# A change to a kernel

A Trainium2 kernel in Tile. Each change is traced through the code before it is run; then its result is given, and at the end why.

## The inputs

From the reference program:

~~~python
kernel_name = 'mk_macaron_d2_jaxref_r8_38b5b1'
~~~

The reference program's inputs, by name, type and shape:

~~~text
L0_attn_x: float32 [8, 256, 128]
L0_attn_w_q: float32 [128, 128]
L0_attn_w_k: float32 [128, 128]
L0_attn_w_v: float32 [128, 128]
L0_attn_w_o: float32 [128, 128]
L0_ffn_W_in: float32 [128, 128]
L0_ffn_in_norm_w: float32 [128]
L0_ffn_Wr: float32 [8, 128]
L0_ffn_expert_bias: float32 [8]
L0_ffn_Wg: float32 [8, 512, 128]
L0_ffn_Wu: float32 [8, 512, 128]
L0_ffn_Wd: float32 [8, 128, 512]
L0_ffn_enorm_w: float32 [8, 128]
L0_ffn_out_norm_w: float32 [128]
L0_ffn_W_out: float32 [128, 128]
L1_attn_W_uv: float32 [128, 256]
L1_attn_W_o: float32 [128, 128]
L1_attn_rpe_in_w: float32 [1, 32]
L1_attn_rpe_hid_w: float32 [3, 32, 32]
L1_attn_rpe_ln_g: float32 [3, 32]
L1_attn_rpe_ln_b: float32 [3, 32]
L1_attn_rpe_out_w: float32 [32, 128]
L1_attn_decay_gamma: float32 [128]
L1_ffn_W_r: float32 [128, 128]
L1_ffn_W_k: float32 [128, 128]
L1_ffn_W_v: float32 [128, 128]
L1_ffn_mu_r: float32 [128]
L1_ffn_mu_k: float32 [128]
~~~

## The kernel

This version passes the check below. Parts that the changes do not touch are left out, as marked.

~~~python
from contextlib import ExitStack
from functools import partial
import concourse.bass as bass
import concourse.tile as tile
from concourse import mybir
from concourse.bass import ts
from concourse.masks import make_identity
from concourse._compat import with_exitstack
F32 = mybir.dt.float32
AF = mybir.ActivationFunctionType
ALU = mybir.AluOpType
AX = mybir.AxisListType
PSUM = bass.MemoryType.PSUM
P = 128
B, S, D = 8, 256, 128
NCH = 4
TPC = 4
CT = TPC * P
H, HD = 16, 8
E, DFF = 8, 512
NFC = DFF // P
FEAT, LAYERS = 32, 3
RMS_EPS = 1.1920928955078125e-07
LN_EPS = 1e-05
GAMMA_LOW = 0.99
BIG = 1e30
I32 = mybir.dt.int32
NTOK = B * S
ROW = D + 1
TT = 256
# ... lines 31 to 34 left out
EARLY = (0, 2), (2, 2), (4, 4), (8, 4), (12, 4)
LATE = (0, 4), (4, 4), (8, 4), (12, 2), (14, 2)
WALL = 3 * DFF + D
@with_exitstack
def macaron_kernel(ctx: ExitStack, tc: tile.TileContext, a: dict, out: bass.AP):
    nc = tc.nc
    const = ctx.enter_context(tc.tile_pool(name="const", bufs=1))
    resid = ctx.enter_context(tc.tile_pool(name="resid", bufs=1))
    norm = ctx.enter_context(tc.tile_pool(name="norm", bufs=2))
    small = ctx.enter_context(tc.tile_pool(name="small", bufs=4))
    xntp = ctx.enter_context(tc.tile_pool(name="xntp", bufs=4))
    banks = ctx.enter_context(ExitStack())
    psum = banks.enter_context(tc.tile_pool(name="psum", bufs=1, space=PSUM))
    turn = {"bank": 0, "pair": 0, "side": ("sa",)}
    def bank(name, tag=None):
        if tag is None or tag == "side":
            tags = ("sa", "sb", "px", "py", "pz") if tag is None else turn["side"]
            tag = tags[turn["bank"] % len(tags)]
            turn["bank"] += 1
        if tag[0] == "p":
            return bank_pair(name, tag)[:, 0, :]
        return psum.tile([P, 512], F32, tag=tag, name=name)
# ... lines 57 to 60 left out
        return psum.tile([P, 2, 512], F32, tag=tag, name=name)
    ident = const.tile([P, P], F32, tag="ident", name="ident")
# ... lines 63 to 65 left out
    mhalf = const.tile([P, 1], F32, tag="mhalf", name="mhalf")
# ... lines 67 to 71 left out
    xs = [resid.tile([P, TPC, D], F32, tag=f"x{c}", name=f"x{c}") for c in range(NCH)]
    def load_x(c):
        nc.sync.dma_start(xs[c], x_src[:, ts(c, TPC), :])
    def pack(name, widths, rows=P):
        t = const.tile([rows, sum(widths)], F32, tag=name, name=name)
        nc.sync.dma_start(t, a[name])
        cuts, o = [], 0
        for w in widths:
            cuts.append(t[:, o : o + w])
            o += w
        return cuts
    load_x(0)
    win, wr_t, inw, eb, tri, slot, base, order, tokid = pack(
        "pack1", [D, E, 1, E, P, 2, E, E, NCH * TPC * 2]
    )
    tokid = tokid.rearrange("p (t k) -> p t k", k=2).bitcast(I32)
    for c in range(1, NCH):
        load_x(c)
    ones = const.tile([P, P], F32, tag="ones", name="ones")
    nc.vector.memset(ones, 1.0)
    zero = const.tile([P, 2 * ROW], F32, tag="zero", name="zero")
    nc.vector.memset(zero, 0.0)
    warm = const.tile([P, 1], F32, tag="warm", name="warm")
# ... lines 95 to 102 stand in the diff
    rpe_hid, rpe_out = pack("pack4", [LAYERS * FEAT, D], rows=FEAT)
    rpe_hid = rpe_hid.rearrange("p (l f) -> p l f", l=LAYERS)
    wq_t, wk_t, wv_t, wo_t, decay, dft, idft, rw_r, rw_k, rw_v, mu_r, mu_k, w_uv, w_go = pack(
        "pack5", [D, D, D, D, D, 2 * 512, 4 * S, D, D, D, 1, 1, 2 * D, D]
    )
    dft = dft.rearrange("p (i f) -> p i f", i=2)
# ... lines 109 to 111 left out
    def fold_mu():
        for dst, src in ((om_r, mu_r), (om_k, mu_k)):
            nc.vector.tensor_scalar(dst, src, -1.0, 1.0, ALU.mult, ALU.add)
    def power_of(out, base, exponent):
        tc.keep_in_program_order(nc.gpsimd.tensor_tensor(out, base, exponent, ALU.pow))
    def bc_last(ap, n):
        return ap.unsqueeze(len(ap.shape)).to_broadcast([*ap.shape, n])
    def inv_rms(src, dst, name, eps=rms_eps):
        n = src.shape[1]
        sq = norm.tile([P, n, D], F32, tag="sq", name=f"sq_{name}")
        nc.scalar.activation(sq, src, AF.Square)
# ... lines 123 to 128 stand in the diff
    def filter_pieces():
        st = {}
        def first():
            st["h"] = rpe.tile([P, 2, FEAT], F32, tag="h", name="rpe_h0")
            for i in range(2):
                nc.scalar.activation(st["h"][:, i, :], rpe_in, AF.Silu, scale=idx_col[:, i : i + 1])
        def normed(l):
            h = st["h"]
            bs = rpe.tile([P, 2, 6], F32, tag="st", name=f"rpe_st{l}")
            mv = rpe.tile([P, 2, 2], F32, tag="mv", name=f"rpe_mv{l}")
            for i in range(2):
                nc.vector.bn_stats(bs[:, i, :], h[:, i, :])
            for i in range(2):
                nc.vector.bn_aggr(mv[:, i, :], bs[:, i, :])
            rs = rpe.tile([P, 2], F32, tag="rs", name=f"rpe_rs{l}")
            nc.vector.tensor_scalar(rs, mv[:, :, 1], LN_EPS, None, ALU.add)
            power_of(rs, rs, mhalf.to_broadcast([P, 2]))
            st["mv"], st["rs"] = mv, rs
        def scaled(l):
            h, mv, rs = st["h"], st["mv"], st["rs"]
            hn = rpe.tile([P, 2, FEAT], F32, tag="hn", name=f"rpe_hn{l}")
            for i in range(2):
                nc.vector.tensor_scalar(
                    hn[:, i, :], h[:, i, :], mv[:, i, 0:1], rs[:, i : i + 1], ALU.subtract, ALU.mult
                )
            row = [P, 2, FEAT]
            nc.vector.tensor_mul(hn, hn, rpe_g[:, l : l + 1, :].to_broadcast(row))
            nc.vector.tensor_add(hn, hn, rpe_b[:, l : l + 1, :].to_broadcast(row))
            st["hn"] = hn
        def turned(name):
            src = st["hn"]
            pt = bank(f"prpe_{name}", "sa")[0:FEAT, 0:S]
# ... lines 161 to 171 left out
        def last():
            pp = bank("prt", "sa")[:, 0 : 2 * D].rearrange("p (i d) -> p i d", i=2)
# ... lines 174 to 176 left out
        pieces = [first]
# ... lines 178 to 185 left out
    def decay_pieces():
        st = {}
        def base_():
            st["lg"] = rpe.tile([P, D], F32, tag="lg", name="lg")
            nc.scalar.activation(st["lg"], decay, AF.Tanh, scale=0.5)
            half = 0.5 * (1.0 - GAMMA_LOW)
            nc.vector.tensor_scalar(st["lg"], st["lg"], half, GAMMA_LOW + half, ALU.mult, ALU.add)
# ... lines 193 to 218 left out
    wout_o = const.tile([P, D], F32, tag="wout_o", name="wout_o")
# ... lines 220 to 231 left out
    def dispatch(f, i, parts, mp):
        t0, nt = parts[i]
        n = f"f{f}_{i}"
        st = {}
        x = xs[t0 // TPC][:, t0 % TPC : t0 % TPC + nt, :]
        hrow = hrows[t0 // TPC][:, t0 % TPC : t0 % TPC + nt]
        slots = slice(t0, t0 + nt)
        def turned():
            pt = bank(f"pxt_{n}", "sa")
            for t in range(nt):
                nc.tensor.transpose(pt[:, ts(t, P)], x[:, t, :], ident)
            st["xt"] = xntp.tile([P, CT], F32, tag="xnt", name=f"xnt_{n}")
            nc.scalar.copy(st["xt"][:, 0 : nt * P], pt[:, 0 : nt * P])
            st["u"] = mp.tile([P, TPC, D + E], F32, tag="u", name=f"u_{n}")[:, 0:nt]
            st["ss"] = small.tile([P, nt], F32, tag="ss", name=f"ss_{n}")
        def measured():
            bs = small.tile([P, nt, 6], F32, tag="ast", name=f"ast_{n}")
            mv = small.tile([P, nt, 2], F32, tag="amv", name=f"amv_{n}")
# ... lines 250 to 255 left out
        def product(i):
            if 2 * i >= nt:
                return
            pp = bank(f"pin_{n}_{i}", "sa" if f else None)[:, 0 : 2 * (D + E)]
            pp = pp.rearrange("p (j d) -> p j d", j=2)
            for j in range(2):
                nc.tensor.matmul(
                    pp[:, j, :], st["xt"][:, ts(2 * i + j, P)], win_r, start=True, stop=True
                )
            u = st["u"][:, 2 * i : 2 * i + 2]
            nc.scalar.copy(u, pp)
            sq = norm.tile([P, 2, D], F32, tag="sq", name=f"sqin_{n}_{i}")
            for j in range(2):
                t = 2 * i + j
                nc.scalar.activation(
                    sq[:, j], u[:, j, 0:D], AF.Square, accum_out=st["ss"][:, t : t + 1]
                )
        def normed():
            ri = small.tile([P, nt], F32, tag="ri", name=f"ri_{n}")
            nc.vector.scalar_tensor_tensor(ri, st["ss"], 1.0 / D, st["z"], ALU.mult, ALU.add)
            if f == 0:
                nc.scalar.activation(ri, ri, AF.Sqrt)
                nc.vector.reciprocal(ri, ri)
# ... lines 279 to 289 stand in the diff
                st["lb"] = small.tile(sh, F32, tag="lb", name=f"lb_{n}")
                nc.vector.tensor_add(st["lb"], st["lg"], eb.unsqueeze(1).to_broadcast(sh))
                st["one"] = small.tile([P, nt, 2, E], F32, tag="one", name=f"one_{n}")
            lb, one = st["lb"], st["one"]
            mx = small.tile([P, nt], F32, tag=f"mx{k}", name=f"mx{k}_{n}")
            nc.vector.tensor_reduce(mx, lb, AX.X, ALU.max)
            eq = small.tile(sh, F32, tag=f"eq{k}", name=f"eq{k}_{n}")
            nc.vector.tensor_tensor(eq, lb, bc_last(mx, E), ALU.is_equal)
            nc.vector.tensor_mul(eq, eq, order.unsqueeze(1).to_broadcast(sh))
            nc.vector.tensor_reduce(mx, eq, AX.X, ALU.max)
            nc.vector.tensor_tensor(one[:, :, k, :], eq, bc_last(mx, E), ALU.is_equal)
            if k == 0:
                nc.vector.scalar_tensor_tensor(lb, one[:, :, 0, :], -BIG, lb, ALU.mult, ALU.add)
            else:
                st["mask"] = small.tile(sh, F32, tag="mask", name=f"mask_{n}")
                nc.vector.tensor_add(st["mask"], one[:, :, 0, :], one[:, :, 1, :])
        def places():
            sh, sh2 = [P, nt, E], [P, nt, 2, E]
            one, mask = st["one"], st["mask"]
            pr = bank(f"prank_{n}", "sa" if f else "sb")[:, 0 : nt * E].rearrange("p (t e) -> p t e", t=nt)
# ... lines 310 to 324 left out
            both = small.tile(sh2, F32, tag="both", name=f"both_{n}")
            nc.vector.tensor_mul(both, st["lg"].unsqueeze(2).to_broadcast(sh2), one)
            nc.vector.tensor_reduce(lsel[:, slots, :], both, AX.X, ALU.add)
            at = small.tile(sh, F32, tag="at_row", name=f"at_row_{n}")
            nc.vector.tensor_add(at, pr, base.unsqueeze(1).to_broadcast(sh))
            nc.vector.tensor_mul(both, at.unsqueeze(2).to_broadcast(sh2), one)
            pos = small.tile([P, nt, 2], F32, tag="pos", name=f"pos_{n}")
            nc.vector.tensor_reduce(pos, both, AX.X, ALU.add)
            st["posi"] = small.tile([P, nt, 2], I32, tag="posi", name=f"posi_{n}")
            nc.vector.tensor_copy(st["posi"], pos)
        def rows(ts_=range(nt)):
            for t in ts_:
                for k in range(2):
                    ins = nc.gpsimd.indirect_dma_start(
                        out=hs,
                        out_offset=bass.IndirectOffsetOnAxis(ap=st["posi"][:, t, k : k + 1], axis=0),
                        in_=hrow[:, t, k, :],
                        in_offset=None,
                    )
                    tc.declare_no_dep(ins.ins, group=f"hs{f}", reason="rows of their own")
# ... lines 345 to 351 stand in the diff
        pc = bank(f"pcnt_{f}", "sb")[:, 0:E]
        nc.tensor.matmul(pc, ones, macc[:, len(parts), :], start=True, stop=True)
        cnt = t_([P, E], "cnt")
        nc.vector.tensor_copy(cnt, pc)
        first = t_([P, E], "first", I32)
        nc.vector.tensor_tensor(first, pc, base, ALU.add)
        zeros(f, first)
        over = t_([P, E, E], "over")
        nc.vector.tensor_tensor(over, bc_last(cnt, E), thr, ALU.is_gt)
        nt = t_([P, E], "nt")
        nc.vector.tensor_reduce(nt, over, AX.X, ALU.add)
        nc.vector.tensor_mul(over, nt.unsqueeze(1).to_broadcast([P, E, E]), upto)
        cum = t_([P, E], "cum")
        nc.vector.tensor_reduce(cum, over, AX.X, ALU.add)
        sh = [P, NT, E]
        le = t_(sh, "le")
        nc.vector.tensor_tensor(le, cum.unsqueeze(1).to_broadcast(sh), tof, ALU.is_le)
        et = t_([P, NT], "et")
        nc.vector.tensor_reduce(et, le, AX.X, ALU.add)
        nc.vector.tensor_mul(le, le, nt.unsqueeze(1).to_broadcast(sh))
# ... lines 372 to 407 left out
        g = mp.tile([P, NCH * TPC, 2], F32, tag="gates", name=f"gates_{f}", bufs=1)
# ... lines 409 to 416 left out
    def experts(f, tab, far, y2, mp, pieces):
# ... lines 418 to 429 left out
        def turn_rows(t):
            n = f"f{f}_{t}"
            pt = bank(f"pht_{n}", "sa")[:, 0:TT]
            for s in range(2):
                nc.tensor.transpose(pt[:, ts(s, P)], hst[t][:, s, 0:D], ident)
            ht[t] = mp.tile([P, TT], F32, tag="ht", name=f"ht_{n}", bufs=2)
            nc.vector.tensor_scalar(ht[t], pt, inw, None, ALU.mult)
# ... lines 437 to 453 left out
        def down(t):
# ... lines 455 to 466 left out
            sq = mp.tile([P, 2, D], F32, tag="ysq", name=f"ysq_{n}", bufs=2)
# ... lines 468 to 475 left out
            for s in range(2):
                ins = nc.gpsimd.indirect_dma_start(
# ... lines 478 to 481 left out
                    bounds_check=2 * NTOK - 1,
                    oob_is_err=False,
                )
                tc.declare_no_dep(ins.ins, group=f"y2{f}", reason="rows of their own")
                tc.add_to_no_dep_group(f"y2{f}", ins.ins)
# ... lines 487 to 489 left out
        turn_rows(0)
        for t in range(NT):
            sg = gate(t)
            if t + 1 < NT:
                turn_rows(t + 1)
            up(t, sg)
            if t < len(pieces):
                pieces[t]()
            if t > 0:
                down(t - 1)
            if t + 3 < NT:
# ... lines 501 to 561 stand in the diff
        n = len(chunks[0])
        for s in range(lag * (len(chunks) - 1) + n):
            for c, stages in enumerate(chunks):
                if 0 <= s - lag * c < n:
                    stages[s - lag * c]()
    def run_experts(f, parts, y2, gp, pieces):
        with tc.tile_pool(name=f"moe{f}", bufs=2, reuse_waits="tile") as mp:
            tab, far = table(f, parts, gp)
            gates = weigh_up(f, gp) if f else None
            experts(f, tab, far, y2, mp, pieces)
        return gates or weigh_up(f, gp)
    def heads(hp):
        qks = [hp.tile([P, 2, 4, CT], F32, tag=f"qk{i}", name=f"qk{i}") for i in range(2)]
        qs, ks = [t[:, 0] for t in qks], [t[:, 1] for t in qks]
        vs = [hp.tile([P, TPC, H, 32], F32, tag=f"v{i}", name=f"v{i}") for i in range(2)]
        ms = [hp.tile([P, 2, H, 32], F32, tag=f"m{i}", name=f"m{i}") for i in range(2)]
        def constant_pieces():
            def lanes(t):
                tc.keep_in_program_order(nc.gpsimd.memset(t, 0.0))
                for gp in range(2):
                    col = (HD + 1) * gp + HD
                    ones_col = t[:, :, ts(gp, H // 2), col : col + 1]
# ... lines 584 to 586 left out
            def ones_row(t):
                row = onehot.unsqueeze(2).to_broadcast([P, 4, CT])
                tc.keep_in_program_order(nc.gpsimd.tensor_copy(t, row))
            return (
                [partial(lanes, t) for t in vs]
                + [partial(clear, t) for t in (*ms, *qs)]
                + [partial(ones_row, t) for t in ks]
            )
# ... lines 595 to 648 stand in the diff
                        for g2 in range(2):
                            nc.tensor.transpose(pt[:, ts(2 * i + g2, P)], osbs[b][:, g2, ts(i, P)], ident)
                    pt = pt.rearrange("p (n e) -> p n e", e=32)
                    pt = pt[:, :, 0 : 2 * (HD + 1)].rearrange("p n (k d) -> p n k d", k=2)
                    ccs[b] = a2.tile([P, H, 2, HD], F32, tag="cc", name=f"cc_{b}")
                    rc = small.tile([P, H, 2], F32, tag="rc", name=f"rc_{b}")
                    nc.vector.reciprocal(rc, pt[:, :, :, HD])
                    nc.vector.tensor_mul(ccs[b], pt[:, :, :, 0:HD], bc_last(rc, HD))
                def turn_heads(b):
                    pc = bank(f"pcc_{b}", "sa")[:, 0:S]
                    for i in range(2):
                        rows = ccs[b][:, ts(i, H // 2)].rearrange("p n k d -> p (n k d)")
                        nc.tensor.transpose(pc[:, ts(i, P)], rows, ident)
                    cts[b] = a2.tile([P, S], F32, tag="ct", name=f"ct_{b}")
                    nc.scalar.copy(cts[b], pc)
                def out_heads(b):
                    pp = bank(f"pwo_{b}", "sa")[:, 0:S].rearrange("p (i d) -> p i d", i=2)
                    for i in range(2):
                        nc.tensor.matmul(pp[:, i, :], cts[b][:, ts(i, P)], wo_t, start=True, stop=True)
                    x = xs[b // 2][:, (b % 2) * 2 : (b % 2) * 2 + 2, :]
                    nc.vector.tensor_add(x, pp, x)
# ... lines 670 to 674 left out
                def scores(s, jp):
                    b, g, c, col = place(s)
# ... lines 677 to 687 left out
                def weights(s, jp):
                    b, g, c, col = place(s)
# ... lines 690 to 705 left out
                def top(s, jp, sc):
                    b, g, _, _ = place(s)
# ... lines 708 to 710 left out
                def turn_top(s):
                    b, g, c, col = place(s)
                    pt = bank_pair(f"pmt_{s}", "py")[:, 0, 0:S]
# ... lines 714 to 721 left out
                    tops[s] = qa
                def power(s, jp, sc):
                    es = a2.tile([P, 2, 2, S], F32, tag="es", name=f"es_{s}_{jp}", bufs=4)
                    nc.scalar.activation(es, sc, AF.Exp, scale=scale)
                    ess[s, jp] = es
                def average(s):
                    b, g, c, _ = place(s)
                    if g == 0:
                        average.po = bank(f"po_{b}", "sb").rearrange("p (g s) -> p g s", g=2)
                    po = average.po[:, g // 2, :]
                    for i in range(2):
                        for j in range(4):
                            nc.tensor.matmul(
                                po[32 * j : 32 * j + 32, :],
                                vs[c][:, (b % 2) * 2 + i, (g % 2) * (H // 2) + (g // 2) * 4 + j, :],
                                ess[s, j // 2][:, j % 2, i, :],
                                start=(g % 2 == 0 and i == 0),
                                stop=(g % 2 == 1 and i == 1),
                            )
                    if g == 3:
                        osbs[b] = a2.tile([P, 2, S], F32, tag="osb", name=f"osb_{b}")
# ... lines 743 to 749 stand in the diff
                    o = 8 * c
# ... lines 751 to 803 stand in the diff
                    step()
# ... lines 805 to 810 stand in the diff
                    new, old, older = s < last, 1 <= s <= last, 2 <= s <= last + 1
                    two = []
                    if older:
                        two.append(weights(s - 2, 1))
                    if new:
                        two.append(scores(s, 0))
                    side_by_side(*two)
                    if older:
                        power(s - 2, 1, two[0][0])
                    if old:
                        turn_top(s - 1)
                    for step in first[s]:
                        step()
                    if new:
                        top(s, 0, two[-1][0])
                    two = []
                    if old:
                        two.append(weights(s - 1, 0))
                    if new:
                        two.append(scores(s, 1))
                    side_by_side(*two)
# ... lines 832 to 840 left out
    def tail(gates, y2):
        with (
            tc.tile_pool(name="work", bufs=1, reuse_waits="tile") as wp,
            tc.tile_pool(name="banks", bufs=1, space=PSUM, reuse_waits="tile") as bp,
        ):
            def work(c, tag, name, shape=(P, TPC, D)):
                return wp.tile(list(shape), F32, tag=f"{tag}{c}", name=f"{name}_{c}")
            def half(c, tag, name):
# ... lines 849 to 851 left out
            def normed(c, n):
                st = {}
                def sums():
                    x = xs[c]
                    bs = small.tile([P, TPC, 6], F32, tag="ast", name=f"bs_{n}_{c}")
                    mv = small.tile([P, TPC, 2], F32, tag="amv", name=f"mv_{n}_{c}")
# ... lines 858 to 861 left out
                    rs = small.tile([P, TPC], F32, tag="ars", name=f"rs_{n}_{c}")
# ... lines 863 to 865 left out
                def rows():
                    off = small.tile([P, TPC], F32, tag="off", name=f"off_{n}_{c}")
# ... lines 868 to 871 left out
                    for t in range(TPC):
                        nc.scalar.activation(
# ... lines 874 to 876 left out
                            bias=off[:, t : t + 1],
                            scale=st["rs"][:, t : t + 1],
                        )
                def turned():
                    st["pt"] = half(c, "a", f"pt_{n}")
                    for t in range(TPC):
                        nc.tensor.transpose(st["pt"][:, ts(t, P)], st["xn"][:, t, :], ident)
# ... lines 884 to 887 left out
            def channel_mix(c, n):
                st, steps = normed(c, n)
                def mixed():
                    pt = st["pt"].rearrange("p (b s) -> p b s", b=2)
# ... lines 892 to 912 left out
                def values():
                    st["pv"] = tokens(half(c, "b", f"pkv_{n}"))
                    project(st["pv"], st["ka"], rw_v)
                def update():
                    th, x = st["th"], xs[c]
                    nc.vector.scalar_tensor_tensor(th, th, 1.0, st["pv"], ALU.add, ALU.mult)
                    nc.vector.scalar_tensor_tensor(x, th, 0.25, x, ALU.mult, ALU.add)
                return [*steps, mixed, keys, receptance, values, update]
            def gated_conv(c):
# ... lines 922 to 926 left out
                def values():
                    pv = tokens(half(c, "b", "pgv"))
                    project(pv, st["xt"], w_uv[:, D : 2 * D])
                    st["v"] = work(c, "D", "gv", seqs)
                    nc.scalar.activation(
                        st["v"].rearrange("p i b d -> p b i d"),
                        pv.rearrange("p (b i) d -> p b i d", b=2),
                        AF.Silu,
                    )
                def gates():
                    pu = half(c, "a", "pgu")
                    nc.tensor.matmul(pu, w_uv[:, 0:D], st["xt"], start=True, stop=True)
# ... lines 939 to 963 left out
                def back():
# ... lines 965 to 978 left out
                def update():
# ... lines 980 to 982 left out
                return [
# ... lines 984 to 992 left out
                    back,
                    gated,
                    update,
                ]
            def store(c):
                nc.sync.dma_start(out_dst[:, ts(c, TPC), :], xs[c])
            rest = [combine(1, c, gates, y2, wp, partial(work, c), partial(half, c)) for c in range(NCH)]
            for c in range(NCH):
                rest[c][0]()
            stagger(
                [
                    [
                        *rest[c][1:],
                        *channel_mix(c, "m0"),
                        *gated_conv(c),
                        *channel_mix(c, "m1"),
                        partial(store, c),
                    ]
                    for c in range(NCH)
# ... lines 1012 to 1028 stand in the diff
        with tc.tile_pool(name="rows0", bufs=2) as gp:
            stagger([dispatch(0, i, EARLY, gp) for i in range(len(EARLY))], 4)
            decays = decay_pieces()
            decays[0]()
            early = filter_pieces()
            with tc.tile_pool(name="heads", bufs=1, reuse_waits="tile") as hp:
                constant_pieces, attention = heads(hp)
                idle = [fold_out, fold_mu, *constant_pieces()]
                idle += [lambda: None] * (len(early) - len(idle))
                gates = run_experts(0, EARLY, y2s[0], gp, [both(*two) for two in zip(early, idle)])
                mixed = combined(0, gates, y2s[0], gp)
                attention(mixed, [dispatch(1, i, LATE, gp) for i in range(len(LATE))], decays[1:])
            gates = run_experts(1, LATE, y2s[1], gp, [])
            banks.close()
            tail(gates, y2s[1])
def _constants():
    import numpy as np
    t = np.arange(S)[:, None]
    angle = np.pi * ((2 * np.arange(S)[None, :] + 1) * t % 1024) / 512.0
# ... lines 1048 to 1062 left out
    onehot = np.zeros((P, 1))
    onehot[HD::32] = 1.0
    return {
        "tri": p < p.T,
        "slot": np.concatenate([p, p + P], axis=1),
        "base": np.tile(REGION * e + 1, (P, 1)),
        "order": np.tile(E - e, (P, 1)),
        "tokid": tokid.view(np.float32),
        "tabc": np.tile(table, (P, 1)),
        "dft": dft.reshape(2, P, 512).transpose(1, 0, 2).reshape(P, -1),
# ... lines 1073 to 1078 stand in the diff
    import concourse.bacc as bacc
    from concourse.bass_utils import run_bass_kernel_spmd
    i = {k: np.asarray(v) for k, v in inputs.items()}
    wd = i["L0_ffn_Wd"].reshape(E, D, NFC, P)
    c = _constants()
    def heads(w):
        return w.reshape(4, 4, HD, D).transpose(3, 1, 0, 2).reshape(D, D)
    def rows(v):
# ... lines 1087 to 1089 left out
    def col(v):
        return v.reshape(P, 1)
    laid = {
        "x": i["L0_attn_x"],
        "pack1": side_by_side(
            i["L0_ffn_W_in"],
            i["L0_ffn_Wr"].T,
            col(i["L0_ffn_in_norm_w"]),
            rows(i["L0_ffn_expert_bias"]),
            c["tri"],
            c["slot"],
            c["base"],
            c["order"],
            c["tokid"],
        ),
        "pack2": c["tabc"].astype(np.float32),
# ... lines 1106 to 1111 stand in the diff
            col(i["L0_ffn_out_norm_w"]),
            i["L0_ffn_W_out"].T,
        ),
        "pack4": side_by_side(
            i["L1_attn_rpe_hid_w"].transpose(1, 0, 2).reshape(FEAT, -1), i["L1_attn_rpe_out_w"]
        ),
        "pack5": side_by_side(
            heads(i["L0_attn_w_q"]),
            heads(i["L0_attn_w_k"]),
            i["L0_attn_w_v"].reshape(2, 2, 4, HD, D).transpose(4, 1, 0, 2, 3).reshape(D, D),
            i["L0_attn_w_o"].reshape(D, 2, 2, 4, HD).transpose(1, 3, 2, 4, 0).reshape(D, D),
            rows(i["L1_attn_decay_gamma"]),
# ... lines 1124 to 1128 left out
            col(i["L1_ffn_mu_r"]),
            col(i["L1_ffn_mu_k"]),
# ... lines 1131 to 1155 left out
~~~

## The check

Each version is built for the chip and then run in the instruction-level simulator with its race detector on. The run must end, and the outputs must be finite and agree with the reference within bounds. A version can fail by a data race, a semaphore race, a deadlock, NaN or inf, wrong values, a read of memory that it has not written, or a refusal by the build. The simulator fills memory that was never written with NaN and refuses most reads of bytes that still belong to an earlier tile. Tile gives a tile its slot at its first write; tiles of one tag take their slots in the order in which the code first writes them, while other ready work may be reordered; a deadlock over slots is found when the kernel is built.

## Change 1, to the kernel above

~~~diff
--- before.py
+++ after.py
@@ -95,8 +95,8 @@
     nc.scalar.activation(warm, rms_eps, AF.Sqrt)
     hs = tc.dram_tile([HS_ROWS, ROW], F32, name="hs")
     (tabc,) = pack("pack2", [2 * E * E + 2 * NT * E + NT])
-    idx_col, onehot, rpe_in, rpe_g, rpe_b, onw, wout_t = pack(
-        "pack3", [2, 1, FEAT, LAYERS * FEAT, LAYERS * FEAT, 1, D]
+    idx_col, onehot, lanes8, rpe_in, rpe_g, rpe_b, onw, wout_t = pack(
+        "pack3", [2, 1, 1, FEAT, LAYERS * FEAT, LAYERS * FEAT, 1, D]
     )
     rpe_g = rpe_g.rearrange("p (l f) -> p l f", l=LAYERS)
     rpe_b = rpe_b.rearrange("p (l f) -> p l f", l=LAYERS)
@@ -123,6 +123,11 @@
         nc.vector.tensor_reduce(dst, sq, AX.X, ALU.add)
         nc.scalar.activation(dst, dst, AF.Sqrt, bias=eps, scale=1.0 / D)
         nc.vector.reciprocal(dst, dst)
+    def both(*pieces):
+        def run():
+            for piece in pieces:
+                piece()
+        return run
     tf = const.tile([P, 4, D], F32, tag="tf", name="tf")
     filt = const.tile([P, 2, D], F32, tag="filt", name="filt")
     rpe = ctx.enter_context(tc.tile_pool(name="rpe", bufs=2))
@@ -279,11 +284,14 @@
                 nc.vector.tensor_copy(hrow[:, :, :, D].bitcast(I32), tokid[:, slots])
             else:
                 power_of(ri, ri, mhalf.to_broadcast([P, nt]))
+            st["ri"] = ri
+        def logits():
             st["lg"] = small.tile([P, nt, E], F32, tag="lg", name=f"lg_{n}")
-            nc.vector.tensor_mul(st["lg"], st["u"][:, :, D : D + E], bc_last(ri, E))
-            for t in range(nt):
+            nc.vector.tensor_mul(st["lg"], st["u"][:, :, D : D + E], bc_last(st["ri"], E))
+        def scaled(ts_=range(nt)):
+            for t in ts_:
                 u = st["u"][:, t, 0:D].unsqueeze(1).to_broadcast([P, 2, D])
-                nc.scalar.activation(hrow[:, t, :, 0:D], u, AF.Copy, scale=ri[:, t : t + 1])
+                nc.scalar.activation(hrow[:, t, :, 0:D], u, AF.Copy, scale=st["ri"][:, t : t + 1])
         def choice(k):
             sh = [P, nt, E]
             if k == 0:
@@ -345,7 +353,9 @@
                     tc.add_to_no_dep_group(f"hs{f}", ins.ins)
                     tc.keep_in_program_order(ins)
         halves, choices = ([partial(p, i) for i in range(2)] for p in (product, choice))
-        return turned, *halves, measured, normed, *choices, places, rows
+        if f == 0:
+            return turned, *halves, measured, both(normed, logits, scaled), *choices, places, rows
+        return turned, *halves, measured, normed, logits, scaled, *choices, places, rows
     def table(f, parts, mp):
         def t_(shape, name, dt=F32):
             return mp.tile(shape, dt, tag=f"tab_{name}", name=f"tab_{name}_{f}", bufs=1)
@@ -501,61 +511,65 @@
                 fetch_rows(t + 3)
                 fetch_weights(t + 3)
         down(NT - 1)
-    def combine(f, c, gates, y2, mp, work=None, half=None):
-        n = f"f{f}_{c}"
-        st = {}
-        work = work or (lambda tag, name: norm.tile([P, TPC, D], F32, tag={"A": "acc", "B": "at", "C": "sq"}[tag], name=f"{name}_{n}"))
+    def combine(f, c, gates, y2, mp, work=None, half=None, tiles=(0, TPC), st=None):
+        t0, nt = tiles
+        n = f"f{f}_{c}_{t0}"
+        here, own = slice(t0, t0 + nt), range(nt)
+        st = {} if st is None else st
+        def work_(tag, name):
+            tag = {"A": "acc", "B": "at", "C": "sq"}[tag]
+            return norm.tile([P, TPC, D], F32, tag=tag, name=f"{name}_{n}")
+        work = work or work_
         half = half or (lambda tag, name: bank(f"{name}_{n}", "side"))
+        my = {}
         def fetch():
-            st["y"] = mp.tile([P, 2, TPC, ROW], F32, tag="y", name=f"y_{n}", bufs=4 if f else 2)
+            if "y" not in st:
+                st["y"] = mp.tile([P, 2, TPC, ROW], F32, tag="y", name=f"y_{n}", bufs=4 if f else 2)
             for k in range(2):
-                r = k * NTOK + c * CT
-                nc.sync.dma_start(st["y"][:, k], y2[r : r + CT, :].rearrange("(t p) c -> p t c", p=P))
+                r = k * NTOK + c * CT + t0 * P
+                src = y2[r : r + nt * P, :].rearrange("(t p) c -> p t c", p=P)
+                nc.sync.dma_start(st["y"][:, k, here], src)
         def sums():
-            y = st["y"]
-            st["cf"] = small.tile([P, 2, TPC], F32, tag="cf", name=f"cf_{n}")
-            nc.vector.tensor_scalar(st["cf"], y[:, :, :, D], 1.0 / D, RMS_EPS, ALU.mult, ALU.add)
-            half = mhalf.unsqueeze(2).to_broadcast([P, 2, TPC])
-            power_of(st["cf"], st["cf"], half)
+            my["cf"] = small.tile([P, 2, nt], F32, tag="cf", name=f"cf_{n}")
+            y = st["y"][:, :, here, D]
+            nc.vector.tensor_scalar(my["cf"], y, 1.0 / D, RMS_EPS, ALU.mult, ALU.add)
+            power_of(my["cf"], my["cf"], mhalf.unsqueeze(2).to_broadcast([P, 2, nt]))
         def added():
-            y, cf = st["y"], st["cf"]
-            nc.vector.tensor_mul(cf, cf, gates[:, ts(c, TPC), :].rearrange("p t k -> p k t"))
+            y, cf = st["y"][:, :, here], my["cf"]
+            at = slice(c * TPC + t0, c * TPC + t0 + nt)
+            nc.vector.tensor_mul(cf, cf, gates[:, at, :].rearrange("p t k -> p k t"))
             acc = work("A", "acc")
-            for t in range(TPC):
-                scale = cf[:, 0, t : t + 1]
-                if f:
-                    nc.scalar.activation(acc[:, t], y[:, 0, t, 0:D], AF.Copy, scale=scale)
-                else:
-                    nc.vector.tensor_scalar(acc[:, t], y[:, 0, t, 0:D], scale, None, ALU.mult)
-            for t in range(TPC):
+            for t in own:
+                nc.scalar.activation(acc[:, t], y[:, 0, t, 0:D], AF.Copy, scale=cf[:, 0, t : t + 1])
+            for t in own:
                 nc.vector.scalar_tensor_tensor(
                     acc[:, t], y[:, 1, t, 0:D], cf[:, 1, t : t + 1], acc[:, t], ALU.mult, ALU.add
                 )
-            st["acc"] = acc
+            my["acc"] = acc
         def turned():
-            acc = st["acc"]
+            acc = my["acc"]
             pt = half("a", "pan")
-            for t in range(TPC):
+            for t in own:
                 nc.tensor.transpose(pt[:, ts(t, P)], acc[:, t, :], ident)
-            st["at"] = work("B", "at").rearrange("p t d -> p (t d)")
-            nc.scalar.copy(st["at"], pt)
-            st["ss"] = small.tile([P, TPC], F32, tag="ss", name=f"oss_{n}")
+            my["at"] = work("B", "at").rearrange("p t d -> p (t d)")
+            nc.scalar.copy(my["at"][:, 0 : nt * P], pt[:, 0 : nt * P])
+            my["ss"] = small.tile([P, nt], F32, tag="ss", name=f"oss_{n}")
             sq = work("C", "osq")
-            for t in range(TPC):
-                nc.scalar.activation(sq[:, t], acc[:, t], AF.Square, accum_out=st["ss"][:, t : t + 1])
+            for t in own:
+                nc.scalar.activation(sq[:, t], acc[:, t], AF.Square, accum_out=my["ss"][:, t : t + 1])
         def produced():
-            ri = small.tile([P, TPC], F32, tag="ri", name=f"ori_{n}")
-            nc.vector.tensor_scalar(ri, st["ss"], 1.0 / D, RMS_EPS, ALU.mult, ALU.add)
-            power_of(ri, ri, mhalf.to_broadcast([P, TPC]))
+            ri = small.tile([P, nt], F32, tag="ri", name=f"ori_{n}")
+            nc.vector.tensor_scalar(ri, my["ss"], 1.0 / D, RMS_EPS, ALU.mult, ALU.add)
+            power_of(ri, ri, mhalf.to_broadcast([P, nt]))
             pp = half("b", "pout").rearrange("p (t d) -> p t d", t=TPC)
-            for t in range(TPC):
-                nc.tensor.matmul(pp[:, t, :], st["at"][:, ts(t, P)], wout_o, start=True, stop=True)
-            st["ri"], st["pp"] = ri, pp
+            for t in own:
+                nc.tensor.matmul(pp[:, t, :], my["at"][:, ts(t, P)], wout_o, start=True, stop=True)
+            my["ri"], my["pp"] = ri, pp
         def update():
-            x = xs[c]
-            for t in range(TPC):
+            x = xs[c][:, here]
+            for t in own:
                 nc.vector.scalar_tensor_tensor(
-                    x[:, t], st["pp"][:, t], st["ri"][:, t : t + 1], x[:, t], ALU.mult, ALU.add
+                    x[:, t], my["pp"][:, t], my["ri"][:, t : t + 1], x[:, t], ALU.mult, ALU.add
                 )
         return fetch, sums, added, turned, produced, update
     def stagger(chunks, lag):
@@ -595,54 +609,83 @@
         def attention(mixing, leaving, filter_ends):
             scale = HD**-0.5
             with tc.tile_pool(name="at2", bufs=2, reuse_waits="tile") as a2:
-                lns, normed, flat, qkc, osbs, ccs, cts, ess, tops = ({} for _ in range(9))
-                def norm_sums(c):
-                    x = xs[c]
-                    st = small.tile([P, TPC, 6], F32, tag="ast", name=f"ast_{c}")
-                    mv = small.tile([P, TPC, 2], F32, tag="amv", name=f"amv_{c}")
-                    for t in range(TPC):
-                        nc.vector.bn_stats(st[:, t, :], x[:, t, :])
-                    for t in range(TPC):
+                lns, normed, flat, osbs, ccs, cts, ess, tops = ({} for _ in range(8))
+                def norm_sums(c, tiles=(0, TPC)):
+                    t0, nt = tiles
+                    st = small.tile([P, nt, 6], F32, tag="ast", name=f"ast_{c}_{t0}")
+                    mv = small.tile([P, nt, 2], F32, tag="amv", name=f"amv_{c}_{t0}")
+                    for t in range(nt):
+                        nc.vector.bn_stats(st[:, t, :], xs[c][:, t0 + t, :])
+                    for t in range(nt):
                         nc.vector.bn_aggr(mv[:, t, :], st[:, t, :])
-                    rs = small.tile([P, TPC], F32, tag="ars", name=f"ars_{c}")
+                    rs = small.tile([P, nt], F32, tag="ars", name=f"ars_{c}_{t0}")
                     nc.vector.tensor_scalar(rs, mv[:, :, 1], LN_EPS, None, ALU.add)
-                    power_of(rs, rs, mhalf.to_broadcast([P, TPC]))
-                    lns[c] = mv, rs
-                def norm_rows(c):
-                    mv, rs = lns[c]
-                    xn = norm.tile([P, TPC, D], F32, tag="xn", name=f"xn_a_{c}")
-                    for t in range(TPC):
-                        nc.vector.tensor_scalar(
-                            xn[:, t, :], xs[c][:, t, :], mv[:, t, 0:1], rs[:, t : t + 1], ALU.subtract, ALU.mult
+                    power_of(rs, rs, mhalf.to_broadcast([P, nt]))
+                    lns[c, t0] = mv, rs
+                def norm_rows(c, tiles=(0, TPC)):
+                    t0, nt = tiles
+                    mv, rs = lns[c, t0]
+                    off = small.tile([P, nt], F32, tag="off", name=f"off_{c}_{t0}")
+                    nc.vector.scalar_tensor_tensor(off, mv[:, :, 0], -1.0, rs, ALU.mult, ALU.mult)
+                    xn = norm.tile([P, TPC, D], F32, tag="xn", name=f"xn_a_{c}_{t0}")
+                    for t in range(nt):
+                        nc.scalar.activation(
+                            xn[:, t, :],
+                            xs[c][:, t0 + t, :],
+                            AF.Identity,
+                            bias=off[:, t : t + 1],
+                            scale=rs[:, t : t + 1],
                         )
-                    normed[c] = xn
-                def turn_rows(c):
-                    pt = bank(f"pxn_a_{c}", "side")
-                    for t in range(TPC):
-                        nc.tensor.transpose(pt[:, ts(t, P)], normed[c][:, t, :], ident)
-                    xt = xntp.tile([P, CT], F32, tag="xnt", name=f"xnt_a_{c}")
-                    nc.scalar.copy(xt, pt)
-                    flat[c] = xt
-                def to_heads(c, i):
-                    pp = bank(f"pqk_{c}_{i}", "side")
-                    nc.tensor.matmul(pp, (wq_t, wk_t)[i], flat[c], start=True, stop=True)
-                    if i == 0:
-                        qkc[c] = a2.tile([P, 2, CT], F32, tag="qkc", name=f"qkc_{c}")
-                    nc.scalar.copy(qkc[c][:, i], pp)
-                    if i == 1:
-                        there = tc.dram_tile([P, 2, CT], F32, name=f"heads{c}")
-                        nc.sync.dma_start(there, qkc[c])
-                        back = there.rearrange("(j g d) i s -> j d i g s", j=4, g=4)
-                        for j in range(4):
-                            nc.sync.dma_start(qks[c % 2][32 * j : 32 * j + HD], back[j])
-                def values(c):
-                    pv = bank(f"pv_{c}", "side").rearrange("p (t d) -> p t d", t=TPC)
-                    for t in range(TPC):
-                        nc.tensor.matmul(pv[:, t, :], flat[c][:, ts(t, P)], wv_t, start=True, stop=True)
+                    normed[c, t0] = xn
+                def turn_rows(c, tiles=(0, TPC)):
+                    t0, nt = tiles
+                    pt = bank(f"pxn_a_{c}_{t0}", "side")
+                    for t in range(nt):
+                        nc.tensor.transpose(pt[:, ts(t, P)], normed[c, t0][:, t, :], ident)
+                    xt = xntp.tile([P, CT], F32, tag="xnt", name=f"xnt_a_{c}_{t0}")
+                    nc.scalar.copy(xt[:, 0 : nt * P], pt[:, 0 : nt * P])
+                    flat[c, t0] = xt
+                def to_heads(c, tiles=(0, TPC)):
+                    t0, nt = tiles
+                    m = nt * P
+                    both = a2.tile([P, 2, CT], F32, tag="qkc", name=f"qkc_{c}_{t0}")[:, :, 0:m]
+                    if 2 * m <= 512:
+                        pp = bank(f"pqk_{c}_{t0}", "side").rearrange("p (i s) -> p i s", i=2)
+                    for i in range(2):
+                        if 2 * m > 512:
+                            pp = bank(f"pqk_{c}_{t0}_{i}", "side").unsqueeze(1)
+                        out = pp[:, i % pp.shape[1], :]
+                        nc.tensor.matmul(out, (wq_t, wk_t)[i], flat[c, t0][:, 0:m], start=True, stop=True)
+                        if 2 * m > 512:
+                            nc.scalar.copy(both[:, i], out)
+                    if 2 * m <= 512:
+                        nc.scalar.copy(both, pp)
+                    there = tc.dram_tile([P, 2, m], F32, name=f"heads{c}_{t0}")
+                    nc.sync.dma_start(there, both)
+                    back = there.rearrange("(j g d) i s -> j d i g s", j=4, g=4)
+                    for j in range(4):
+                        nc.sync.dma_start(
+                            qks[c % 2][32 * j : 32 * j + HD, :, :, t0 * P : t0 * P + m], back[j]
+                        )
+                def heads_of_first(g):
+                    m = P - HD * g
+                    pp = bank(f"pqk1_{g}", "side").rearrange("p (i s) -> p i s", i=2)
+                    for i in range(2):
+                        w = (wq_t, wk_t)[i][:, HD * g : P]
+                        nc.tensor.matmul(pp[0:m, i, :], w, flat[0, 0][:, 0:S], start=True, stop=True)
+                    nc.vector.tensor_scalar(
+                        ks[0][0:m, g, 0:S], pp[0:m, 1, :], lanes8[0:m], onehot[0:m], ALU.mult, ALU.add
+                    )
+                    nc.scalar.activation(qs[0][0:m, g, 0:S], pp[0:m, 0, :], AF.Copy, scale=lanes8[0:m])
+                def values(c, tiles=(0, TPC)):
+                    t0, nt = tiles
+                    pv = bank(f"pv_{c}_{t0}", "side").rearrange("p (t d) -> p t d", t=TPC)[:, 0:nt]
+                    for t in range(nt):
+                        nc.tensor.matmul(pv[:, t, :], flat[c, t0][:, ts(t, P)], wv_t, start=True, stop=True)
                     pv = pv.rearrange("p t (h d) -> p t h d", h=H)
                     for gp in range(2):
                         col, h = (HD + 1) * gp, ts(gp, H // 2)
-                        nc.scalar.copy(vs[c % 2][:, :, h, col : col + HD], pv[:, :, h, :])
+                        nc.scalar.copy(vs[c % 2][:, t0 : t0 + nt, h, col : col + HD], pv[:, :, h, :])
                 def turn_back(b):
                     pt = bank(f"pot_{b}", "sa")
                     for i in range(2):
@@ -743,7 +786,7 @@
                         nc.scalar.copy(osbs[b], average.po)
                 last = 4 * B
                 first, second = ({s: [] for s in range(last + 8)} for _ in range(2))
-                def at(s, one, two, *more):
+                def at(s, one, two=None, *more):
                     first[s] += [one] if one else []
                     second[s] += [p for p in (two, *more) if p]
                 for c in range(NCH):
@@ -751,53 +794,76 @@
                     b = 2 * c
                     at(o + 6, partial(turn_back, b), partial(turn_heads, b))
                     at(o + 7, partial(out_heads, b), None)
-                    at(o + 10, partial(turn_back, b + 1), partial(turn_heads, b + 1))
-                    at(o + 11, partial(out_heads, b + 1), None)
-                    turned, half0, half1, measured, normed_, choice0, choice1, places, rows = leaving[c]
+                    if c < NCH - 1:
+                        at(o + 10, partial(turn_back, b + 1), partial(turn_heads, b + 1))
+                        at(o + 11, partial(out_heads, b + 1), None)
+                    turned, half0, half1, measured, normed_, logits, scaled, *choices, places, rows = leaving[c]
                     if c < NCH - 2:
+                        n = c + 1
                         at(o + 12, None, turned)
-                        at(o + 13, None, half0, measured)
-                        at(o + 15, None, half1)
-                        at(o + 16, None, None, normed_)
-                        at(o + 18, None, choice0)
-                        at(o + 19, None, choice1)
-                        at(o + 20, None, None, places)
+                        at(o + 13, None, half0)
+                        at(o + 14, half1, measured)
+                        at(o + 15, None, normed_)
+                        at(o + 16, None, logits)
+                        at(o + 17, None, choices[0], partial(scaled, [0, 1]))
+                        at(o + 19, None, partial(scaled, [2, 3]))
+                        at(o + (20 if n < NCH - 2 else 18), None, choices[1])
+                        at(o + (21 if n < NCH - 2 else 19), None, places)
                         for i in range(TPC):
-                            at(o + 21 + i, None, partial(rows, [i]))
+                            at(o + (21 if n < NCH - 2 else 20) + i, None, partial(rows, [i]))
                     elif c == NCH - 2:
-                        at(o + 12, turned, half0, measured)
-                        at(o + 13, half1, None, normed_)
-                        at(o + 14, None, choice0)
-                        at(o + 15, None, choice1, places, rows)
+                        at(o + 12, None, turned)
+                        at(o + 13, half0, half1, measured)
+                        at(o + 14, normed_)
+                        at(o + 15, logits, choices[0])
+                        at(o + 16, choices[1], scaled)
+                        at(o + 17, places, rows)
                     else:
-                        at(o + 8, turned, half0, half1, measured)
-                        at(o + 9, normed_, choice0)
-                        at(o + 10, None, choice1, places, rows)
-                        turned, half0, half1, measured, normed_, choice0, choice1, places, rows = leaving[NCH]
-                        at(o + 12, turned, half0, half1, measured)
-                        at(o + 13, normed_, choice0, choice1, places, rows)
-                    if 1 <= c < NCH - 1:
+                        at(o + 8, turned, half0, half1, measured, normed_)
+                        at(o + 9, logits, scaled, choices[0])
+                        t2, h20, h21, measured2, normed2, logits2, scaled2, *choices2, places2, rows2 = leaving[NCH]
+                        at(
+                            o + 10,
+                            partial(turn_back, b + 1),
+                            choices[1],
+                            partial(turn_heads, b + 1),
+                            partial(out_heads, b + 1),
+                            t2,
+                            measured2,
+                            places,
+                            h20,
+                            rows,
+                            h21,
+                            normed2,
+                            logits2,
+                            scaled2,
+                            *choices2,
+                            places2,
+                            rows2,
+                        )
+                    if c < NCH - 1:
                         n = c + 1
-                        sums, added, turned, produced, update = mixing[n]
-                        at(o - 2, None, None, sums)
-                        at(o - 1, None, None, added)
-                        at(o, turned, produced)
-                        at(o + 1, update, partial(norm_sums, n))
-                        at(o + 2, None, partial(norm_rows, n))
-                        at(o + 3, None, partial(turn_rows, n))
-                        at(o + 4, partial(to_heads, n, 0), partial(to_heads, n, 1))
-                        at(o + 5, partial(values, n), None)
+                        sums, added, turned, produced, update = mixing[n + 1]
+                        at(o - 1 if c else 0, sums if not c else None, sums if c else None)
+                        at(o, None, added)
+                        at(o + 1, turned, produced)
+                        at(o + 2, None, update)
+                        at(o + 3, None, partial(norm_sums, n))
+                        at(o + 4, None, partial(norm_rows, n))
+                        at(o + 5, partial(turn_rows, n), partial(to_heads, n))
+                        at(o + 6, None, partial(values, n))
                 turn["side"] = ("sa", "px", "py", "pz")
                 for step in filter_ends:
                     step()
+                seqs = (0, 2), (2, 2)
                 ahead = [
                     [
-                        *mixing[c],
-                        *(partial(step, c) for step in (norm_sums, norm_rows, turn_rows)),
-                        *(partial(to_heads, c, i) for i in range(2)),
-                        partial(values, c),
+                        *mixing[i],
+                        *(partial(step, 0, seqs[i]) for step in (norm_sums, norm_rows, turn_rows)),
+                        partial(heads_of_first, 0) if i == 0 else partial(to_heads, 0, seqs[i]),
+                        partial(values, 0, seqs[i]),
                     ]
-                    for c in range(2)
+                    for i in range(2)
                 ]
                 lag = 2
                 for i, step in enumerate(ahead[0]):
@@ -805,6 +871,8 @@
                     if i >= lag:
                         ahead[1][i - lag]()
                 turn["side"] = ("sa",)
+                for g in range(1, 4):
+                    at(g - 1, partial(heads_of_first, g), None)
                 for i, step in enumerate(ahead[1][-lag:]):
                     at(i, step, None)
                 for s in range(last + 8):
@@ -1012,17 +1080,16 @@
                 ],
                 3,
             )
-    def both(*pieces):
-        def run():
-            for piece in pieces:
-                piece()
-        return run
     def combined(f, gates, y2, gp):
-        chunks = [combine(f, c, gates, y2, gp) for c in range(NCH)]
-        for chunk in chunks[:2]:
-            chunk[0]()
-        ahead = [chunk[0] for chunk in chunks[2:]] + [lambda: None] * 2
-        return [(sums, both(rest[0], fetch), *rest[1:]) for fetch, (_, sums, *rest) in zip(ahead, chunks)]
+        shared = {}
+        units = [combine(f, 0, gates, y2, gp, tiles=(t, 2), st=shared) for t in (0, 2)]
+        units += [combine(f, c, gates, y2, gp) for c in range(1, NCH)]
+        for fetch, *_ in units[:3]:
+            fetch()
+        lists = [list(rest) for _, *rest in units]
+        for after, ahead in ((1, 3), (2, 4)):
+            lists[after][1] = both(lists[after][1], units[ahead][0])
+        return lists
     EN = mybir.EngineType
     y2s = [tc.dram_tile([2 * NTOK, ROW], F32, name=f"y2{f}") for f in range(2)]
     with tc.manual_schedule(engines={EN.PE, EN.DVE, EN.Activation, EN.SP}):
@@ -1073,6 +1140,7 @@
         "idft": (dft.T / S).reshape(4, P, S).transpose(1, 0, 2).reshape(P, -1),
         "idx_col": np.concatenate([p, p + P], axis=1),
         "onehot": onehot,
+        "lanes8": p % 32 < HD,
     }
 def kernel(**inputs):
     import numpy as np
@@ -1106,6 +1174,7 @@
         "pack3": side_by_side(
             c["idx_col"],
             c["onehot"],
+            c["lanes8"],
             rows(i["L1_attn_rpe_in_w"]),
             rows(i["L1_attn_rpe_ln_g"]),
             rows(i["L1_attn_rpe_ln_b"]),
~~~

### Trace

1. The hunks in order.
 - `pack3` gains a one-column `lanes8`. `both` moves up within the kernel's top level.
 - `dispatch` splits `normed` into `normed`, `logits` and `scaled`, passing `st["ri"]` (pool `small`, tag `ri`, bufs 4).
 - `combine` takes `tiles` and a shared `st`. It touches tags `y`, `cf`, `acc`, `at`, `sq`, `ss`, `ri` and banks from `half`.
 - The attention helpers take `tiles`. `to_heads` now makes one `qkc` tile and a DRAM tile per call, and `heads_of_first(g)` writes `ks[0]` and `qs[0]` straight from PSUM.
 - The `at(...)` timetable is rewritten, and chunk 0 becomes two half units in `ahead`.
 - `combined` returns five units.
 - The host code adds `lanes8` to the constants and to `pack3`.

2. `pack3`. Kernel widths are `[2, 1, 1, FEAT, ...]`. The host order is `idx_col`, `onehot`, `lanes8`, `rpe_in_w`, so the new column sits third in both. `"lanes8": p % 32 < HD` is one column of zeros and ones, boolean like `tri`, which is packed the same way. The names match, and the DMA in `pack` writes the bytes before any read.

3. `dispatch`. For f == 0 the tuple holds `both(normed, logits, scaled)`, so `st["ri"]` exists before `logits` reads it and the number of stages stays at nine. For f == 1 there are eleven entries. The unpack `turned, half0, half1, measured, normed_, logits, scaled, *choices, places, rows` leaves two in `choices`. For chunk 0 the order is `normed_` at 15, `logits` at 16, `choices[0]` and `scaled([0,1])` at 17, `scaled([2,3])` at 19, `rows` from 21. Each row of `hrow` is written before its scatter. No fault here.

4. `combine` indices. Units 0 and 1 cover tiles 0..1 and 2..3 of chunk 0. With t0 = 2, `r = k * NTOK + 0 + 256`, and the source has 256 rows going into `st["y"][:, k, 2:4]`. Unit 1 finds `"y" in st`, so both halves share one slot. `gates[:, 2:4, :]` matches. In the tail, `partial(work, c)` and `partial(half, c)` still land in the `work` and `half` parameters.
 The `y` tag has two slots: the shared tile and unit 2's. `lists[1][1] = both(added, units[3] fetch)` runs after both halves' `added`, so the shared slot can be released. `lists[2][1]` fetches unit 4 after unit 2's `added`. This closes.

5. `heads_of_first(g)`. m = 128, 120, 112, 104 for g = 0..3. Output row p is head channel 8g + p. For p = 32j + d with d < 8 that is (j, g, d) in the layout `(j g d)`, as the scatter in `to_heads` has it. Other rows become 0 in `qs[0]`, and 0 or 1 by `onehot` in `ks[0]`.
 For g = 3, row 104 is not written here, but `ones_row` wrote it earlier. Each operand starts at partition 0, and the vector instruction has one PSUM tensor input with pointer scalars beside it. The Trainium skill's PSUM page allows one tensor input from PSUM and does not count pointer scalars. Operands and values are sound.

6. Banks in the attention loop. Before the loop, `turn["side"] = ("sa",)` is set, so `bank(name, "side")` returns `psum.tile([P, 512], F32, tag="sa")` from a pool with `bufs=1`. Users of that one slot are mixing `turned` and `produced`, `turn_rows`, `to_heads`, `heads_of_first`, `values`, `turn_back`, `turn_heads`, `out_heads`, and the f = 1 `dispatch` `turned`, `product` and `places`. Which of them leaves the slot occupied on return? In the printed bodies each drains its own bank, except `produced`. That one stores `my["pp"]`, and `update` reads it later through `nc.vector.scalar_tensor_tensor(x[:, t], my["pp"][:, t], ...)`. Nothing else using `sa` may therefore stand between `produced` and `update`.

7. Timetable for c = 0, o = 0, n = 1, `mixing[2]`. `at` puts `one` in `first` and the rest in `second`.
 - `at(o + 1, turned, produced)`: `turned` in `first[1]`, `produced` in `second[1]`.
 - `at(o + 2, None, update)`: `update` in `second[2]`.
 - `for g in range(1, 4): at(g - 1, partial(heads_of_first, g), None)`: g = 1 in `first[0]`, g = 2 in `first[1]`, g = 3 in `first[2]`.
 - `ahead[1][-2:]`: `to_heads` in `first[0]`, `values` in `first[1]`.
 Between `second[1]` and `second[2]` lies `first[2]`, which holds `heads_of_first(3)`. The call that runs `second[s]` is in the lines left out, but the printed body runs `first[s]` near the top of each trip with no run of `second` before it.

8. What does `heads_of_first(3)` do at s = 2? It asks for `bank("pqk1_3", "side")`, tag `sa`. Its first write is a matmul. The slot belongs to unit 2's `pout`, whose last reader is `update` on VectorE. The matmul thus waits for `update`.
 The same function then issues `nc.vector.tensor_scalar(ks[0][0:m, 3, 0:S], pp[0:m, 1, :], ...)`, ahead of `update` in program order. The code stands under `tc.manual_schedule(engines={EN.PE, EN.DVE, EN.Activation, EN.SP})`, so VectorE is in the manually ordered set.

9. Could the order be relaxed, so that `update` slips in front? With VectorE in written order it cannot. The Trainium skill's PSUM page also states that the VectorE queue is strict FIFO, so once queued in that order, `update` cannot overtake the `tensor_scalar`. The cycle is: matmul `pqk1_3` waits for `update` to free `sa`; `update` stands behind `tensor_scalar` on VectorE; `tensor_scalar` waits for matmul `pqk1_3`. There is no exit from it. Timing plays no part, since it is an ordering of slots visible when the kernel is built.

10. Is this peculiar to s = 2? For c = 1, o = 8: `produced` is in `second[9]` and `update` in `second[10]`. From c = 0, `at(o + 10, partial(turn_back, b + 1), partial(turn_heads, b + 1))` puts `turn_back(1)` in `first[10]`, which takes `sa` and drains it with `nc.vector.reciprocal` and `tensor_mul` before `update`. `turn_heads(1)` also precedes `update` in `second[10]`, having been inserted during c = 0. For c = 2, `first[18]` holds `turn_back(3)` in the same way. The cycle recurs.

11. Comparison with the removed lines: `at(o, turned, produced)` and `at(o + 1, update, ...)` put `update` in `first[o + 1]`. It was inserted by the c loop before the `ahead[1]` steps, so at s = 1 it came ahead of the other `sa` user. The removed timetable kept the two adjacent on that bank; the new one separates them by a whole `first` list.

12. Remaining places. Before the loop, `side` is `("sa", "px", "py", "pz")`. With lag 2, a `pout` has few rival allocations before its `update`, and four tags rotate. `flat[0, 0]` lives in `xntp` (bufs 4) until s = 2, and only `flat[0, 2]` is allocated meanwhile, so that closes. The long `at(o + 10, ...)` for the last chunk drains each `sa` tile within its own step.

13. Weighing. Operands, indices and first writes hold. The `sa` slot cycle at s = 2 is certain under the fixed engine order and is met before the ones at 10 and 18. The forecast is a slot deadlock found when the kernel is built: `heads_of_first(3)` needs the bank that `produced` still holds for `update`.

Verdict before the run: it deadlocks (chance of passing: 5 in 100).

### Result

The version deadlocked.

~~~text
DeadlockException: Deadlock detected!
Tile pqk1_3_2646 (needed by I-2647, InstMatmult from kernel.py::675) is waiting for a slot of tag 'sa' of pool 'psum' (bufs=1); all of that tag's slots are held by pout_f0_1_0_2624.
If the tiles on a line above must be live at the same time, raise bufs= for their tag or give some of them another tag.
  line 1221, in kernel: with tile.TileContext(nc) as tc:
~~~

## Trying a fix

Steps 6 to 10 found this fault. `pqk1_3_2646`, first written by matmul I-2647, is the bank of `heads_of_first(3)`; `pout_f0_1_0_2624` is the bank that `produced` leaves for `update`. A repair must let `update` directly follow `produced`, for c = 0, 1 and 2 alike.

~~~diff
--- before.py
+++ after.py
@@ -847,6 +847,5 @@
                         at(o - 1 if c else 0, sums if not c else None, sums if c else None)
                         at(o, None, added)
-                        at(o + 1, turned, produced)
-                        at(o + 2, None, update)
+                        at(o + 1, turned, produced, update)
                         at(o + 3, None, partial(norm_sums, n))
                         at(o + 4, None, partial(norm_rows, n))
~~~

`at` appends `produced` and `update` next to each other in `second[o + 1]`, so no user of `sa` can come between them at s = 1, 9 or 17. `norm_sums` still follows at o + 3. No tile is added, and `pout` lives for a shorter time. The remaining risk is a second fault that the deadlock hid, in the new head writes, the longer life of `u` and `ri`, or the left-out part of the loop; the printed lifetimes fit their slots. Chance of passing: 88 in 100.

The patched version passed the check.

The run confirms that the patched timetable builds and passes, though it was not run on a chip. "A repair must let `update` directly follow `produced`" asks too much: it is enough that no other user of `sa` comes between them. The patch cures the fault and gives up the gap between the two steps, in which VectorE had other work. Mending only `at(g - 1, partial(heads_of_first, g), None)` would leave `turn_back` between them at s = 10 and 18; that was not run.

## Why change 1 failed

The rule is that a tag with one slot cannot pass to a new tile before the last reader of the old one, and that reader cannot pass an instruction written earlier on its engine. It comes from `bufs=1` and from `manual_schedule`. Before the change, `update` stood alone in the printed entries of `first[9]` and `first[17]`, right after the list with `produced`, so no printed user of `sa` in either list came between them.

On a chip. The build stops while the instructions are being ordered, so no program exists and nothing reaches a chip.

The trace in hindsight. Steps 7 to 9 decided it, and they hold. Step 11 is false in "at s = 1 it came ahead of the other `sa` user": the removed block was guarded by `if 1 <= c < NCH - 1`, so its first `update` stood in `first[9]` (o = 8), with `produced` in `second[8]`. Step 6 is too strict in "Nothing else using `sa` may therefore stand between `produced` and `update`": `turn_heads` in `second[10]` and `second[18]`, which is read by `nc.scalar.copy` and not on VectorE and stands directly in front of `update`, would by itself only wait for `update` and close no cycle. The recurrence at 10 and 18 in step 10 fits the printed lists but was not run by itself; the patched version has no such gap at any of the three places. Step 7 leaned on the left-out call that runs `second[s]`; the message fits that order.

To carry over. When a hand-written timetable is shifted in a manually scheduled kernel, list for each one-slot bank tag every step between the one that fills a tile and the one that last reads it, in insertion order within a list. Any step there that takes the same tag, and whose own reader precedes the awaited one on an engine, closes a cycle. So does any other instruction ahead of the awaited reader on its engine that waits, directly or through other instructions, for the new tile's first write.
